# A change to a kernel

A Trainium2 kernel in raw Bass. Each change is traced through the code before it is run; then its result is given, and at the end why.

## The inputs

From the reference program:

~~~python
kernel_name = 'mk_adj_resnorm_d2_adj_r2_df4b3c'
_drawn_inputs = setup_inputs
def setup_inputs(seed: int=0):
    np.random.seed(seed)
    _w = jnp.asarray
    def _rec_inputs():
        import jax
        import jax.numpy as jnp
        _gk = jax.random.key(seed)
        x = -0.0002928 + 1 * jax.random.normal(jax.random.fold_in(_gk, 1), (4096, 256), jnp.float32)
        _a = jax.random.bernoulli(jax.random.fold_in(_gk, 2), 0.00195312, (4096, 4096))
        adj = _a.astype(jnp.int32)
        return (x, adj)
    x, adj = _rec_inputs()
    def _L0_gnn_setup():
        import jax, jax.numpy as jnp
        import numpy as np
        EPS = 1e-08
        key = jax.random.key(seed)
        k1, k2, k3 = jax.random.split(key, 3)
        N, IN_DIM, OUT_DIM = (4096, 256, 256)
        h = jax.random.normal(k1, (N, IN_DIM), dtype=jnp.float32)
        adj = jax.random.randint(k2, (N, N), 0, 2, dtype=jnp.int32)
        W = jax.random.normal(k3, (OUT_DIM, IN_DIM), dtype=jnp.float32) * (1.0 / np.sqrt(IN_DIM))
        return {'h': h, 'adj': adj, 'W': W}
    _L0_gnn_all = _L0_gnn_setup()
    _L0_gnn_in = {k: v for k, v in _L0_gnn_all.items() if k in ('W',)}
    del _L0_gnn_all
    def _L1_gnn_setup():
        import jax, jax.numpy as jnp
        import numpy as np
        N, D_IN, D_OUT = (4096, 256, 256)
        key = jax.random.key(seed)
        ks = jax.random.split(key, 8)
        scale_in = 1.0 / np.sqrt(D_IN)
        scale_cat = 1.0 / np.sqrt(2 * D_OUT)
        return {'x': jax.random.normal(ks[0], (N, D_IN), dtype=jnp.float32), 'adj': jax.random.randint(ks[1], (N, N), 0, 2, dtype=jnp.int32), 'W_self': jax.random.uniform(ks[2], (D_IN, D_OUT), jnp.float32, -scale_in, scale_in), 'b_self': jax.random.uniform(ks[3], (D_OUT,), jnp.float32, -scale_in, scale_in), 'W_nb': jax.random.uniform(ks[4], (D_IN, D_OUT), jnp.float32, -scale_in, scale_in), 'b_nb': jax.random.uniform(ks[5], (D_OUT,), jnp.float32, -scale_in, scale_in), 'W_comb': jax.random.uniform(ks[6], (2 * D_OUT, D_OUT), jnp.float32, -scale_cat, scale_cat), 'b_comb': jax.random.uniform(ks[7], (D_OUT,), jnp.float32, -scale_cat, scale_cat)}
    _L1_gnn_all = _L1_gnn_setup()
    _L1_gnn_in = {k: v for k, v in _L1_gnn_all.items() if k in ('W_self', 'b_self', 'W_nb', 'b_nb', 'W_comb', 'b_comb')}
    del _L1_gnn_all
    return {'x': x, 'adj': adj, 'L0_gnn_W': _L0_gnn_in['W'], 'L1_gnn_W_self': _L1_gnn_in['W_self'], 'L1_gnn_b_self': _L1_gnn_in['b_self'], 'L1_gnn_W_nb': _L1_gnn_in['W_nb'], 'L1_gnn_b_nb': _L1_gnn_in['b_nb'], 'L1_gnn_W_comb': _L1_gnn_in['W_comb'], 'L1_gnn_b_comb': _L1_gnn_in['b_comb']}
def setup_inputs(seed=0):
    import zlib
    import numpy as np
    out = dict(_drawn_inputs(seed))
    spreads = {}
    factors = {'L1_gnn_b_self': 6.224, 'L1_gnn_b_nb': 5.27, 'L1_gnn_b_comb': 3.169}
    for name, (base, spread) in spreads.items():
        noise = np.random.default_rng([zlib.crc32(name.encode()), seed]).standard_normal(out[name].shape)
        drawn = base * np.exp(spread * noise) if base else spread * noise
        out[name] = jnp.asarray(drawn.astype(out[name].dtype))
    for name, factor in factors.items():
        out[name] = (out[name] * factor).astype(out[name].dtype)
    return out
~~~

## The kernel

This version passes the check below. Parts that the changes do not touch are left out, as marked.

~~~python
import concourse.bass as bass
from concourse import mybir
from contextlib import ExitStack
import math
N, D, P = 4096, 256, 128
KD = D // P
NT = N // P
SUB = 4
SW = SUB * P
NS = N // SW
BITS = 8
NC = NT // BITS
UNITS = BITS // 2
UPS = NC * UNITS
QUARTER = N // 4
VW = 2 * D + 2
LOW = D + 2
# ... lines 18 to 21 left out
X1_SCALE = 2048.0
MASK_ONE = 2.0
EXP_BIAS = -1.0 + 13.0 * math.log(2.0)
def gnn_kernel(nc, x, adj, w0, w_self, b_self, w_nb, b_nb, w_comb, b_comb, out):
# ... lines 26 to 28 left out
    ds = bass.ds
    ctx = ExitStack()
    with ctx:
# ... lines 32 to 35 left out
        X = sb("X", [P, NT, D], f32)
        similar = sb("similar", [P, 2, KD, N], f16)
        values = sb("values", [P, NT, VW], f16)
# ... lines 39 to 48 left out
        M1 = sb("M1", [P, KD, D], f32)
        M2 = sb("M2", [P, KD, D], f32)
        bias = sb("bias", [P, D], f32)
        ident32 = sb("ident32", [P, P], f32)
# ... lines 53 to 56 left out
        bcol = sb("bcol", [P, 2 * KD], f32)
        norm2 = sb("norm2", [P, NT], f32)
        rnorm = sb("rnorm", [P, SUB], f32)
        mixed = sb("mixed", [P, SUB, D], f32)
# ... lines 61 to 71 left out
        stage = sb("stage", [P, SUB, D], f32)
        Wh = words[:, :, :, :].rearrange("p s c w -> p (s c w)").bitcast(f32).rearrange(
            "p (t d) -> p t d", d=D)
# ... lines 75 to 81 stand in the diff
        bcomb_in = wst[:, 6, :]
        bcast = wstT[:, 6:8, :].rearrange("p a (b n) -> p (a b) n", n=P)
        mask_flat = mask[:, :, :].rearrange("p b w -> p (b w)")
        xT = mask_flat[:, 0:4 * SW].bitcast(f32).rearrange("p (t k n) -> p t k n", t=SUB, k=KD)
        unit = mask_flat[:, 4 * SW:8 * SW].bitcast(f16).rearrange("p (h t d) -> p h t d", h=2, t=SUB)
# ... lines 87 to 92 stand in the diff
        feat = late[:, 2048:3072].rearrange("p (t d) -> p t d", d=D)
        result = late[:, 3072:4096].rearrange("p (t d) -> p t d", d=D)
# ... lines 95 to 101 stand in the diff
        consts, staged, ln_done = sem("consts"), sem("staged"), sem("layernorm_done")
        pool_step = sem("pool_step")
        w_t, w_tc = sem("w_transposed"), sem("w_copied")
        bc_done, fused, fused_copied = sem("bias_columns"), sem("weights_fused"), sem("fused_copied")
        xt_done, xt_copied = sem("x_transposed"), sem("x_copied")
        wh_done, wh_copied, sq_done = sem("wh_done"), sem("wh_copied"), sem("squares_done")
        n2_done, rn_done = sem("norm2_done"), sem("rnorm_done")
        unit_hi, unit_done = sem("unit_high"), sem("unit_done")
        ut_done, ut_copied = sem("unit_transposed"), sem("unit_copied")
# ... lines 111 to 120 left out
        sims, exps, highs, lows, masked, attended = (
            sem("sims"), sem("exps"), sem("highs"), sem("lows"), sem("masked"), sem("attended"))
# ... lines 123 to 126 left out
        x1_hi, x1_split = sem("x1_high"), sem("x1_split")
# ... lines 128 to 134 left out
        def since(eng, s, v):
            if not (isinstance(v, int) and v <= 0):
                eng.wait_ge(s, v)
        def pair_of(k):
            return UNITS - 1 - k % UNITS
# ... lines 140 to 143 left out
        def units_computed(s):
            return sum(1 for k in range(UNITS) if computed(s, k))
        def computed_before(s, c, k):
            return NC * sum(units_computed(i) for i in range(s)) + units_computed(s) * c + k
        def unit_at(s, c, k):
            return UPS * s + UNITS * c + k
        def quarter(tile, r):
            return 4 * tile + r + 1
        @block.sync
# ... lines 153 to 158 stand in the diff
                             adj[ds(tile * P, P), r * QUARTER:(r + 1) * QUARTER]).then_inc(adj_ready[r % 2], 16)
# ... lines 160 to 170 stand in the diff
                    since(sp, sims, unit_at(s, c, k) - 1)
                    sp.wait_ge(kept_done[s], 16 * NC * s)
                    sp.dma_start(mirror_in[:, k % 2, kk, :, :, :],
                                 kept[b, ds(c, 1), s, :, :, :, :].rearrange("o p t h n -> (o p) t h n")).then_inc(
                                     mirror_ready[b], 16)
            def keep_exps(s, c, k):
                for kk in computed(s, k):
                    b = 2 * pair_of(k) + kk
                    if b > s:
                        sp.wait_ge(lows, computed_before(s, c, k) + 1)
                        sp.dma_start(kept[s, :, b, :, ds(c, 1), :, :].rearrange("t p o h n -> p t (o h n)"),
                                     exps_split[:, k % 2, kk, :, :, :].rearrange("p t h n -> p t (h n)")).then_inc(
                                         kept_done[b], 16)
            def traffic(s, c):
                end = isinstance(c, int) and c == NC - 1
                for k in range(UNITS):
                    if k + 2 < UNITS:
# ... lines 188 to 192 left out
                    if s + 1 < NS and not (s + 2 == NS and end and k >= 2):
                        next_adj(SUB * (s + 1) + c, k)
# ... lines 195 to 199 left out
            def stage_x1(s):
                sp.dma_start(stage[:, :, :], X[:, ds(s * SUB, SUB), :]).then_inc(staged, 16)
            def store(s):
                sp.wait_ge(ln_done, NS + s + 1)
                sp.dma_start(out[ds(s * SW, SW), :].rearrange("(t p) d -> p t d", p=P),
                             result).then_inc(stored, 16)
            sp.wait_ge(ln_done, NS)
            stage_x1(0)
            with sp.Fori(1, NS) as s:
                sp.wait_ge(x1t_done, s)
# ... lines 210 to 212 left out
            sp.wait_ge(stored, 16 * NS)
        @block.gpsimd
        def _(pool):
# ... lines 216 to 221 left out
            for t, one in ((ident32, 1.0), (ident16, 1.0), (identb, 1.0), (diag2, MASK_ONE)):
                last = nc.gpsimd.affine_select(out=t[:], in_=t[:], compare_op=ALU.not_equal, fill=one, base=0,
                                               pattern=[[-1, P]], channel_multiplier=1)
            last.then_inc(consts, 1)
            with pool.Fori(0, NS) as g:
# ... lines 227 to 234 left out
            with pool.Fori(0, 2 * NS) as at:
                pool.wait_ge(var_done, at + 1)
# ... lines 237 to 239 left out
        def _(pe):
            pe.wait_ge(consts, 1)
            pe.wait_ge(w_in, 16 * 3)
            for i, w in enumerate((w0_in, wself_in, wnb_in)):
                for ko in range(KD):
                    for ki in range(KD):
# ... lines 246 to 263 stand in the diff
                for t in range(SUB):
                    for k in range(KD):
                        at = (t * KD + k) * P
                        last = nc.tensor.transpose(ps_flat[:, at:at + P],
                                                   stage[:, t, k * P:(k + 1) * P], ident32[:])
                last.then_inc(xt_done, 1)
            def project(g):
                pe.wait_ge(xt_copied, g + 1)
                since(pe, wh_copied, g)
                for t in range(SUB):
                    for k in range(KD):
                        last = nc.tensor.matmul(ps_flat[:, 1024 + t * D:1024 + (t + 1) * D], xT[:, t, k, :],
                                                w0T[:, k, :], start=(k == 0), stop=(k == KD - 1))
                last.then_inc(wh_done, 1)
            def transpose_unit(g):
                pe.wait_ge(unit_done, g + 1)
                since(pe, ut_copied, g)
                dst = ps_flat[:, 3072:4096].bitcast(f16)
                for h in range(2):
                    for k in range(KD):
                        for t in range(SUB):
                            at = (h * KD + k) * SW + t * P
# ... lines 286 to 292 stand in the diff
            with pe.Fori(1, NS - 1) as g:
                transpose_x(g + 1)
                project(g)
# ... lines 296 to 301 stand in the diff
                since(pe, masked, n - 1)
                for kk in mirrored(s, k):
                    b = 2 * pair_of(k) + kk
                    pe.wait_ge(mirror_ready[b], 16 * (NC * (s - b - 1) + c + 1))
                    dst = sim_ps[k % 2][:, kk * SW:(kk + 1) * SW].bitcast(f16)
                    for h in range(2):
                        for t in range(SUB):
                            at = h * SW + t * P
                            last = nc.tensor.transpose(dst[:, at:at + P], mirror_in[:, k % 2, kk, t, h, :], ident16[:])
                for kk in computed(s, k):
                    jb = NC * (2 * pair_of(k) + kk) + c
                    terms = [(hj, hi, d) for hj, hi in ((0, 0), (0, 1), (1, 0)) for d in range(KD)]
                    for i, (hj, hi, d) in enumerate(terms):
                        last = nc.tensor.matmul(sim_ps[k % 2][:, kk * SW:(kk + 1) * SW],
                                                similar[:, hj, d, ds(jb * P, P)],
                                                similar[:, hi, d, s * SW:(s + 1) * SW],
                                                start=(i == 0), stop=(i == len(terms) - 1))
                last.then_inc(sims, 1)
            def attend(s, c, k):
                n = unit_at(s, c, k)
                first = isinstance(c, int) and c == 0 and k == 0
                end = isinstance(c, int) and c == NC - 1 and k == UNITS - 1
                pe.wait_ge(masked, n + 1)
                if first:
                    since(pe, attn_read, s)
                for kk in range(2):
                    jb = NC * (2 * pair_of(k) + kk) + c
                    row = values[:, ds(jb, 1), :].rearrange("p o w -> p (o w)")
                    for t in range(SUB):
                        hi = Ph[:, k, kk, t * P:(t + 1) * P]
                        lo = Pl[:, k, kk, t * P:(t + 1) * P]
                        nc.tensor.matmul(out_ps[:, t, 0:D + 1], hi, row[:, 0:D + 1],
                                         start=first and kk == 0, stop=False, skip_group_check=True)
                        nc.tensor.matmul(out_ps[:, t, 0:D], hi, row[:, LOW:LOW + D],
                                         start=False, stop=False, skip_group_check=True)
                        last = nc.tensor.matmul(out_ps[:, t, 0:D + 1], lo, row[:, 0:D + 1],
                                                start=False, stop=end and kk == 1, skip_group_check=True)
# ... lines 339 to 361 stand in the diff
                    attend(s, 0, q - 2)
                with pe.Fori(1, NC) as c:
                    for q in range(UNITS):
                        similarities(s, c, q)
                        attend(s, c - 1 if q < 2 else c, (q - 2) % UNITS)
            for s in range(NS):
# ... lines 368 to 378 stand in the diff
                            at = (LOW if h else 0) + k * P
                            last = nc.tensor.matmul(ps[:, k, :],
                                                    x1s[:, ds(jb, 1), at:at + P].rearrange("p o n -> p (o n)"),
                                                    mask16[:, b, :],
                                                    start=first and b == 0 and h == 0,
                                                    stop=end and b == BITS - 1 and h == 1, skip_group_check=True)
                    last.then_inc(mask_used, 1)
            def transpose_x1(s):
                since(pe, x1t_copied, s)
                pe.wait_ge(staged, 16 * (NS + s + 1))
                for t in range(SUB):
                    for k in range(KD):
                        at = 1024 + (t * KD + k) * P
                        last = nc.tensor.transpose(
                            ps_flat[:, at:at + P],
                            stage[:, t, k * P:(k + 1) * P], ident32[:])
                last.then_inc(x1t_done, 1)
            def features(s):
                pe.wait_ge(x1t_copied, s + 1)
                pe.wait_ge(agg_copied, 2 * s + 2)
                since(pe, feat_sum, s)
                for t in range(SUB):
                    for k in range(KD):
                        nc.tensor.matmul(ps[:, 4 + t, 0:D], x1T[:, t, k, :], M1[:, k, :],
                                         start=(k == 0), stop=(k == KD - 1))
                    for k in range(KD):
                        last = nc.tensor.matmul(ps[:, 4 + t, D:2 * D], aggT[:, k, t * P:(t + 1) * P], M2[:, k, :],
                                                start=(k == 0), stop=(k == KD - 1))
                last.then_inc(feat_done, 1)
# ... lines 408 to 423 stand in the diff
                layer_tile(s, False)
            features(NS - 1)
        @block.scalar
        def _(act):
# ... lines 428 to 431 left out
            act.dma_start(wcomb_in, rows(w_comb)).then_inc(wc_in, 16)
            for i, b in enumerate((b_self, b_nb)):
                for k in range(KD):
                    act.dma_start(bcol[:, KD * i + k:KD * i + k + 1],
                                  b[k * P:(k + 1) * P].rearrange("(p o) -> p o", o=1)).then_inc(wc_in, 16)
# ... lines 437 to 445 stand in the diff
                nc.scalar.copy(wh, ps_flat[:, 1024:2048].rearrange("p (t d) -> p t d", d=D)).then_inc(wh_copied, 1)
                act.wait_ge(wh_copied, g + 1)
                for t in range(SUB):
                    last = nc.scalar.activation(sign_junk[:, t * D:(t + 1) * D],
                                                Wh[:, ds(g * SUB + t, 1), :].rearrange("p o d -> p (o d)"),
                                                ACT.Square, accum_out=norm2[:, ds(g * SUB + t, 1)])
                last.then_inc(sq_done, 1)
            def keep_unit(g):
                act.wait_ge(ut_done, g + 1)
                nc.scalar.copy(similar[:, :, :, ds(g * SW, SW)].rearrange("p h k n -> p (h k) n"),
                               ps_flat[:, 3072:4096].bitcast(f16).rearrange("p (a n) -> p a n", a=2 * KD)).then_inc(
                                   ut_copied, 1)
            def count_degree(tile, r, squared=None):
                act.wait_ge(bits_done, quarter(tile, r))
                act.wait_ge(sq_done, NS if squared is None else squared)
                since(act, deg_done, quarter(tile, r) - 1)
# ... lines 462 to 492 stand in the diff
                nc.scalar.activation(values[:, ds(g * SUB, SUB), 0:D], Wh[:, ds(g * SUB, SUB), :], ACT.Copy,
                                     scale=big[:, 2:3]).then_inc(vh_done, 1)
            def unit_exps(s, c, k):
# ... lines 496 to 499 left out
                z = sim_ps[k % 2][:, kks[0] * SW:2 * SW]
                act.wait_ge(sims, unit_at(s, c, k) + 1)
                nc.scalar.activation(z, z, ACT.Exp, bias=exp_bias[:], scale=1.0 / SIM_SCALE ** 2).then_inc(exps, 1)
                act.wait_ge(exps, f + 1)
                since(act, masked, unit_at(s, c, k) - 1)
                for sp_, cp in (((s, c),) if k >= 2 else ((s, c - 1),)):
                    if isinstance(cp, int) and cp < 0:
                        sp_, cp = s - 1, NC - 1
                    if sp_ >= 0:
                        for kk in computed(sp_, k + 2):
                            b = 2 * pair_of(k + 2) + kk
                            if b > sp_:
                                act.wait_ge(kept_done[b], 16 * (NC * sp_ + cp + 1))
                nc.scalar.copy(exps_split[:, k % 2, kks[0]:2, :, 0, :].rearrange("p k t n -> p (k t) n"),
                               z.rearrange("p (t n) -> p t n", n=P)).then_inc(highs, 1)
            def iteration(s, c):
                for k in range(UNITS):
                    unit_exps(s, c, k)
                    if s + 1 < NS:
                        count_degree(SUB * (s + 1) + c, k)
            for s in range(NS):
                act.wait_ge(words_t, s + 1)
                if s == 0:
                    act.wait_ge(vl_done, NS)
                nc.scalar.copy(words[:, s, :, :].rearrange("p c w -> p (c w)"), word_ps).then_inc(words_stored, 1)
# ... lines 525 to 530 stand in the diff
                nc.scalar.mul(aggT[:, 0, :], ps[:, 0, :], 1.0 / (MASK_ONE * X1_SCALE)).then_inc(agg_copied, 1)
                act.wait_ge(x1t_done, s + 1)
                nc.scalar.copy(x1T, ps_flat[:, 1024:2048].rearrange("p (t k n) -> p t k n", t=SUB, k=KD)).then_inc(
                    x1t_copied, 1)
# ... lines 535 to 549 stand in the diff
                since(dve, wh_done, g)
                nc.vector.tensor_copy(xT, ps_flat[:, 0:1024].rearrange("p (t k n) -> p t k n", t=SUB, k=KD)).then_inc(
                    xt_copied, 1)
            def guard_norms(g):
                dve.wait_ge(sq_done, g + 1)
                since(dve, unit_done, g)
                nc.vector.tensor_scalar(rnorm[:], norm2[:, ds(g * SUB, SUB)], EPS_SIM, 1.0 / SIM_SCALE ** 2,
                                        ALU.add, ALU.mult).then_inc(n2_done, 1)
            def split_units(g):
                dve.wait_ge(rn_done, g + 1)
                since(dve, ut_done, g)
                for t in range(SUB):
                    row = Wh[:, ds(g * SUB + t, 1), :].rearrange("p o d -> p (o d)")
                    last = nc.vector.tensor_scalar(unit[:, 0, t, :], row, rnorm[:, t:t + 1], None, ALU.mult)
                last.then_inc(unit_hi, 1)
                dve.wait_ge(unit_hi, g + 1)
                for t in range(SUB):
                    row = Wh[:, ds(g * SUB + t, 1), :].rearrange("p o d -> p (o d)")
                    last = nc.vector.scalar_tensor_tensor(unit[:, 1, t, :], row, rnorm[:, t:t + 1],
                                                          unit[:, 0, t, :], ALU.mult, ALU.subtract)
                last.then_inc(unit_done, 1)
            def pack(tile, r):
                m = quarter(tile, r)
                dve.wait_ge(adj_ready[r % 2], 16 * (2 * tile + r // 2) + 16)
                since(dve, deg_done, m - 2)
                since(dve, pairs_done, m - 2)
                for i in range(2):
                    last = nc.vector.tensor_scalar(bits[:, r % 2, i * SW:(i + 1) * SW],
                                                   adj_in[:, r % 2, i * SW:(i + 1) * SW],
                                                   0, float(2 ** (2 * r + i)), ALU.is_gt, ALU.mult)
                last.then_inc(bits_done, 1)
                dve.wait_ge(bits_done, m)
                since(dve, sums_done, 3 * tile + r - 1)
                nc.vector.tensor_tensor(out=pair[:, r % 2, :], in0=bits[:, r % 2, 0:SW],
                                        in1=bits[:, r % 2, SW:2 * SW], op=ALU.add).then_inc(pairs_done, 1)
                dve.wait_ge(pairs_done, m)
            def add_pair(s, t, r):
                tile = SUB * s + t
                if r == 0:
                    return
                if r == 1:
                    since(dve, words_t, s)
                row = row_words[:, ds(t, 1), :].rearrange("p o w -> p (o w)")
                if r > 1:
                    dve.wait_ge(sums_done, 3 * tile + r - 1)
# ... lines 595 to 600 stand in the diff
                split_units(g)
            def group_and_words(g):
                copy_xt(g + 1)
                for r in range(4):
                    pack(g - (NS - SUB - 1), r)
                    add_pair(0, g - (NS - SUB - 1), r)
                    if r == 1:
                        guard_norms(g)
                split_units(g)
            group_and_words(NS - SUB - 1)
            with dve.Fori(NS - SUB, NS - 1) as g:
# ... lines 612 to 617 stand in the diff
            nc.vector.tensor_scalar(big[:, 0:1], big[:, 0:1], EPS_SIM, None, ALU.add).then_inc(max_done, 1)
            dve.wait_ge(scale_done, 1)
            nc.vector.tensor_scalar(big[:, 2:3], big[:, 2:3], VAL_TOP, None, ALU.mult)
            nc.vector.tensor_scalar(big[:, 3:4], big[:, 3:4], 1.0 / VAL_TOP, None, ALU.mult).then_inc(vscale_done, 1)
            dve.wait_ge(vscale_done, 1)
            with dve.Fori(0, NS) as g:
                dve.wait_ge(vh_done, g + 1)
                nc.vector.scalar_tensor_tensor(values[:, ds(g * SUB, SUB), LOW:LOW + D], Wh[:, ds(g * SUB, SUB), :],
                                               big[:, 2:3], values[:, ds(g * SUB, SUB), 0:D],
                                               ALU.mult, ALU.subtract).then_inc(vl_done, 1)
            def unpack(s, c):
                since(dve, masked, UPS * s + UNITS * c)
                w = words[:, s, ds(c, 1), :].rearrange("p a w -> p (a w)")
                for b in range(BITS):
# ... lines 632 to 634 left out
                dve.wait_ge(unpacked, NC * s + c + 1)
                own = mask16[:, s, ds(c * P, P)]
                nc.vector.tensor_tensor(out=own, in0=own, in1=diag2[:], op=ALU.max).then_inc(diag_done, 1)
                dve.wait_ge(diag_done, NC * s + c + 1)
            def unit_low(s, c, k):
# ... lines 640 to 645 left out
                nc.vector.tensor_tensor(out=split[:, :, 1, :], in0=z, in1=split[:, :, 0, :],
                                        op=ALU.subtract).then_inc(lows, 1)
            def unit_mask(s, c, k):
# ... lines 649 to 667 left out
                last.then_inc(masked, 1)
            def read_attention(s):
                dve.wait_ge(attended, UPS * (s + 1))
                since(dve, attn_read, s)
                since(dve, ln_done, s)
                nc.vector.reciprocal(rsum[:], out_ps[:, :, D]).then_inc(rs_done, 1)
                dve.wait_ge(rs_done, s + 1)
                nc.vector.tensor_scalar(rsum[:], rsum[:], big[:, 3:4], None, ALU.mult).then_inc(rs_scaled, 1)
                dve.wait_ge(rs_scaled, s + 1)
                for t in range(SUB):
                    row = X[:, ds(SUB * s + t, 1), :].rearrange("p o d -> p (o d)")
                    last = nc.vector.scalar_tensor_tensor(mixed[:, t, :], out_ps[:, t, 0:D], rsum[:, t:t + 1], row,
                                                          ALU.mult, ALU.add)
                last.then_inc(attn_read, 1)
            def moments_of(tiles, at):
# ... lines 683 to 686 left out
                dve.wait_ge(st_done, at + 1)
                even, odd = stats[:, :, 0:3], stats[:, :, 3:6]
                nc.vector.tensor_tensor(out=mean_sum[:], in0=even[:, :, 1], in1=odd[:, :, 1], op=ALU.add)
                nc.vector.tensor_tensor(out=mean_gap[:], in0=even[:, :, 1], in1=odd[:, :, 1], op=ALU.subtract)
                nc.vector.tensor_tensor(out=squares[:], in0=even[:, :, 2], in1=odd[:, :, 2],
                                        op=ALU.add).then_inc(parts_done, 1)
                dve.wait_ge(parts_done, 2 * at + 1)
                nc.vector.tensor_scalar(mean[:], mean_sum[:], 0.5, None, ALU.mult)
                nc.vector.tensor_tensor(out=gap2[:], in0=mean_gap[:], in1=mean_gap[:], op=ALU.mult)
                nc.vector.tensor_scalar(squares[:], squares[:], 1.0 / D, EPS_LN, ALU.mult, ALU.add).then_inc(
                    parts_done, 1)
                dve.wait_ge(parts_done, 2 * at + 2)
                nc.vector.scalar_tensor_tensor(rstd[:], gap2[:], 0.25, squares[:], ALU.mult, ALU.add).then_inc(
                    var_done, 1)
            def normalise(dst, tiles, at):
                dve.wait_ge(rstd_done, at + 1)
                for t in range(SUB):
                    last = nc.vector.tensor_scalar(dst(t), tiles(t), mean[:, t:t + 1], rstd[:, t:t + 1],
                                                   ALU.subtract, ALU.mult)
                last.then_inc(ln_done, 1)
            def x_tile(s):
                return lambda t: X[:, ds(SUB * s + t, 1), :].rearrange("p o d -> p (o d)")
            def mixed_tile(t):
                return mixed[:, t, :]
            def iteration(s, c, finish):
# ... lines 712 to 724 stand in the diff
                    if finish and k == 3:
                        normalise(x_tile(s - 1), mixed_tile, s - 1)
            for s in range(NS):
                dve.wait_ge(words_stored, s + 1)
                iteration(s, 0, s > 0)
                with dve.Fori(1, NC) as c:
                    iteration(s, c, False)
            def unpack_late(s, c, begin):
                w = words[:, ds(s, 1), ds(c, 1), :].rearrange("p o a w -> p (o a w)")
                for b in range(BITS):
                    if not begin:
                        dve.wait_ge(mask_used, BITS * (NC * s + c - 1) + b + 1)
                    nc.vector.tensor_scalar(mask[:, b, :], w, 14 - b, 0x4000,
                                            ALU.logical_shift_left, ALU.bitwise_and).then_inc(mask_ready, 1)
            dve.wait_ge(deg_done, 4 * NT)
            nc.vector.tensor_reduce(out=rdeg[:], in_=degree[:], op=ALU.add, axis=AX.X).then_inc(deg_sum, 1)
            dve.wait_ge(deg_sum, 1)
            nc.vector.tensor_scalar(rdeg[:], rdeg[:], 1.0, None, ALU.max).then_inc(deg_max, 1)
            dve.wait_ge(deg_max, 1)
# ... lines 744 to 761 stand in the diff
                nc.vector.tensor_scalar(aggT[:, 1, :], ps[:, 1, :], 1.0 / (MASK_ONE * X1_SCALE), None,
                                        ALU.mult).then_inc(agg_copied, 1)
            def finish_features(s):
                dve.wait_ge(feat_done, s + 1)
                since(dve, ln_done, NS + s)
                nc.vector.tensor_tensor(out=feat, in0=ps[:, 4:8, 0:D],
                                        in1=bias[:].rearrange("p (o d) -> p o d", o=1).broadcast_to([P, SUB, D]),
                                        op=ALU.add).then_inc(feat_b, 1)
                dve.wait_ge(feat_b, s + 1)
                for t in range(SUB):
                    last = nc.vector.scalar_tensor_tensor(feat[:, t, :], ps[:, 4 + t, D:2 * D],
                                                          rdeg[:, ds(SUB * s + t, 1)], feat[:, t, :],
                                                          ALU.mult, ALU.add)
                last.then_inc(feat_sum, 1)
                dve.wait_ge(feat_sum, s + 1)
                nc.vector.scalar_tensor_tensor(feat, feat, 0.0, X[:, ds(SUB * s, SUB), :],
                                               ALU.max, ALU.add).then_inc(feat_res, 1)
                dve.wait_ge(feat_res, s + 1)
                moments_of(lambda t: feat[:, t, :], NS + s)
                since(dve, stored, 16 * s)
                normalise(lambda t: result[:, t, :], lambda t: feat[:, t, :], NS + s)
# ... lines 783 to 792 stand in the diff
                layer_tile(s, False)
            finish_features(NS - 1)
_INS = ['x', 'adj', 'L0_gnn_W', 'L1_gnn_W_self', 'L1_gnn_b_self', 'L1_gnn_W_nb', 'L1_gnn_b_nb',
# ... lines 796 to 811 left out
~~~

## The check

Each version is built for the chip and then run in the instruction-level simulator with its race detector on. The run must end, and the outputs must be finite and agree with the reference within bounds. A version can fail by a data race, a semaphore race, a deadlock, NaN or inf, wrong values, a read of memory that it has not written, or a refusal by the build. The simulator fills memory that was never written with NaN and refuses most reads of bytes that still belong to an earlier tile.

## Change 1, to the kernel above

~~~diff
--- before.py
+++ after.py
@@ -75,7 +75,7 @@
         wst = Ph[:, :, :, :].rearrange("p q k w -> p (q k w)").bitcast(f32).rearrange(
             "p (a d) -> p a d", d=D)
         w0_in, wself_in, wnb_in, wcomb_in = (
-            wst[:, 0:2, :], wst[:, 2:4, :], wst[:, 4:6, :], values[:, 0:4, 0:2 * D].bitcast(f32))
+            wst[:, 0:2, :], wst[:, 2:4, :], wst[:, 4:6, :], mixed[:, :, :])
         wstT = Pl[:, :, :, :].rearrange("p q k w -> p (q k w)").bitcast(f32).rearrange(
             "p (a d) -> p a d", d=D)
         w0T, wselfT, wnbT = wstT[:, 0:2, :], wstT[:, 2:4, :], wstT[:, 4:6, :]
@@ -87,6 +87,8 @@
         mask16 = mask_flat.bitcast(f16).rearrange("p (b w) -> p b w", w=SW)
         mask_pairs = mask_flat.bitcast(f16).rearrange("p (q w) -> p q w", w=2 * SW)
         x1s = values
+        Xc = X[:, :, :].rearrange("p (b c) d -> p c b d", c=NC)
+        x1c = x1s[:, :, :].rearrange("p (b c) d -> p c b d", c=NC)
         late = similar[:, :, :, :].rearrange("p h k n -> p (h k n)").bitcast(f32)
         aggT = late[:, 0:1024].rearrange("p (k n) -> p k n", k=KD)
         x1T = late[:, 1024:2048].rearrange("p (t k n) -> p t k n", t=SUB, k=KD)
@@ -95,7 +97,7 @@
         ps = ctx.enter_context(nc.psum_tensor("ps", [P, 8, 512], f32))
         ps_flat = ps[:, :, :].rearrange("p b w -> p (b w)")
         sim_ps = [ps_flat[:, 0:1024], ps_flat[:, 1024:2048]]
-        word_ps = sim_ps[0].bitcast(bf16)
+        word_ps = sim_ps[1].bitcast(bf16)
         out_ps = ps[:, 4:8, :]
         kept = nc.dram_tensor("kept_exps", (NS, NC, NS, P, SUB, 2, P), f16, kind="Internal").ap()
         x_first, x_rest, w_in, wc_in = sem("x_first"), sem("x_rest"), sem("w_in"), sem("wc_in")
@@ -153,6 +155,7 @@
         def _(sp):
             xv = x.rearrange("(t p) d -> p t d", p=P)
             sp.dma_start(X[:, 0:SUB, :], xv[:, 0:SUB, :]).then_inc(x_first, 16)
+            sp.dma_start(stage[:, :, :], xv[:, 0:SUB, :]).then_inc(staged, 16)
             sp.dma_start(X[:, SUB:NT, :], xv[:, SUB:NT, :]).then_inc(x_rest, 16)
             def load_adj(tile, r):
                 sp.dma_start(adj_in[:, r % 2, :],
@@ -160,11 +163,20 @@
             def next_adj(tile, r):
                 sp.wait_ge(bits_done, quarter(tile, r))
                 load_adj(tile if r < 2 else tile + 1, (r + 2) % 4)
+            def stage_x(g):
+                since(sp, xt_done, g)
+                sp.dma_start(stage[:, :, :], X[:, ds(g * SUB, SUB), :]).then_inc(staged, 16)
             load_adj(0, 0)
             load_adj(0, 1)
-            with sp.Fori(0, SUB) as t:
+            sp.wait_ge(x_rest, 16)
+            with sp.Fori(1, NS - SUB + 1) as g:
+                stage_x(g)
+            with sp.Fori(0, SUB - 1) as t:
+                stage_x(t + (NS - SUB + 1))
                 for r in range(4):
                     next_adj(t, r)
+            for r in range(4):
+                next_adj(SUB - 1, r)
             def load_mirror(s, c, k):
                 for kk in mirrored(s, k):
                     b = 2 * pair_of(k) + kk
@@ -246,18 +258,6 @@
                         last = nc.tensor.transpose(ps[:, i, ki * D + ko * P:ki * D + (ko + 1) * P],
                                                    w[:, ko, ki * P:(ki + 1) * P], ident32[:])
             last.then_inc(w_t, 1)
-            pe.wait_ge(w_tc, 1)
-            pe.wait_ge(wc_in, 16 * 6)
-            pe.wait_ge(bc_done, 1)
-            for i, wT in enumerate((wselfT, wnbT)):
-                for kd in range(KD):
-                    for km in range(KD):
-                        nc.tensor.matmul(ps[:, 3 + i, kd * D:(kd + 1) * D], wT[:, km, kd * P:(kd + 1) * P],
-                                         wcomb_in[:, KD * i + km, :], start=(km == 0), stop=(km == KD - 1))
-            for k in range(2 * KD):
-                last = nc.tensor.matmul(ps[:, 5, 0:D], bcast[:, k, :], wcomb_in[:, k, :],
-                                        start=(k == 0), stop=(k == 2 * KD - 1))
-            last.then_inc(fused, 1)
             def transpose_x(g):
                 since(pe, xt_copied, g)
                 pe.wait_ge(staged, 16 * g + 16)
@@ -286,7 +286,7 @@
                             last = nc.tensor.transpose(dst[:, at:at + P], unit[:, h, t, k * P:(k + 1) * P],
                                                        ident16[:])
                 last.then_inc(ut_done, 1)
-            pe.wait_ge(fused_copied, 2)
+            pe.wait_ge(w_tc, 2)
             transpose_x(0)
             transpose_x(1)
             project(0)
@@ -296,6 +296,19 @@
                 transpose_unit(g - 1)
             project(NS - 1)
             transpose_unit(NS - 2)
+            pe.wait_ge(wh_copied, NS)
+            pe.wait_ge(w_tc, 1)
+            pe.wait_ge(wc_in, 16 * 6)
+            pe.wait_ge(bc_done, 1)
+            for i, wT in enumerate((wselfT, wnbT)):
+                for kd in range(KD):
+                    for km in range(KD):
+                        nc.tensor.matmul(ps[:, 4 + i, kd * D:(kd + 1) * D], wT[:, km, kd * P:(kd + 1) * P],
+                                         wcomb_in[:, KD * i + km, :], start=(km == 0), stop=(km == KD - 1))
+            for k in range(2 * KD):
+                last = nc.tensor.matmul(ps[:, 3, 0:D], bcast[:, k, :], wcomb_in[:, k, :],
+                                        start=(k == 0), stop=(k == 2 * KD - 1))
+            last.then_inc(fused, 1)
             transpose_unit(NS - 1)
             def similarities(s, c, k):
                 n = unit_at(s, c, k)
@@ -339,23 +352,26 @@
                 last.then_inc(attended, 1)
             def transpose_words(s):
                 pe.wait_ge(sums_done, 3 * SUB * (s + 1))
-                since(pe, masked, UPS * s - 1)
+                since(pe, masked, UPS * s)
                 for t in range(SUB):
                     for c in range(NC):
                         last = nc.tensor.transpose(word_ps[:, c * SW + t * P:c * SW + (t + 1) * P],
                                                    row_words[:, t, c * P:(c + 1) * P], identb[:])
                 last.then_inc(words_t, 1)
             def attention_tile(s, begin):
+                if begin:
+                    pe.wait_ge(ut_copied, NS)
+                else:
+                    attend(s - 1, NC - 1, UNITS - 2)
+                similarities(s, 0, 0)
+                if begin:
+                    pe.wait_ge(fused_copied, 2)
                 transpose_words(s)
                 if begin:
-                    pe.wait_ge(ut_copied, NS)
                     pe.wait_ge(vl_done, NS)
                 else:
-                    attend(s - 1, NC - 1, UNITS - 2)
+                    attend(s - 1, NC - 1, UNITS - 1)
                 pe.wait_ge(words_stored, s + 1)
-                similarities(s, 0, 0)
-                if not begin:
-                    attend(s - 1, NC - 1, UNITS - 1)
                 similarities(s, 0, 1)
                 for q in range(2, UNITS):
                     similarities(s, 0, q)
@@ -368,11 +384,15 @@
                 attention_tile(s, s == 0)
             for k in (UNITS - 2, UNITS - 1):
                 attend(NS - 1, NC - 1, k)
-            def aggregate(s, c):
+            def aggregate(s, c, begin):
                 first = isinstance(c, int) and c == 0
                 end = isinstance(c, int) and c == NC - 1
+                if begin:
+                    pe.wait_ge(x1_split, 1 if first else c + 2)
                 for b in range(BITS):
                     pe.wait_ge(mask_ready, BITS * (NC * s + c) + b + 1)
+                    if begin and first and b == BITS - 1:
+                        pe.wait_ge(x1_split, 2)
                     for k in range(KD):
                         for h in range(2):
                             jb = NC * b + c
@@ -408,16 +428,12 @@
             def layer_tile(s, begin):
                 if not begin:
                     pe.wait_ge(agg_copied, 2 * s)
-                else:
-                    pe.wait_ge(x1_split, 1)
-                aggregate(s, 0)
+                aggregate(s, 0, begin)
                 if not begin:
                     features(s - 1)
-                else:
-                    pe.wait_ge(x1_split, NC)
                 with pe.Fori(1, NC - 1) as c:
-                    aggregate(s, c)
-                aggregate(s, NC - 1)
+                    aggregate(s, c, begin)
+                aggregate(s, NC - 1, begin)
                 transpose_x1(s)
             layer_tile(0, True)
             with pe.Fori(1, NS) as s:
@@ -437,9 +453,6 @@
             act.dma_start(bcomb_in, b_comb.rearrange("(o d) -> o d", o=1).broadcast_to([P, D])).then_inc(wc_in, 16)
             act.wait_ge(w_t, 1)
             nc.scalar.copy(wstT[:, 2:6, :], ps[:, 1:3, :].rearrange("p i (k d) -> p (i k) d", k=KD)).then_inc(w_tc, 1)
-            act.wait_ge(fused, 1)
-            nc.scalar.copy(M1[:, :, :], ps[:, 3, :].rearrange("p (k d) -> p k d", k=KD))
-            nc.scalar.copy(M2[:, :, :], ps[:, 4, :].rearrange("p (k d) -> p k d", k=KD)).then_inc(fused_copied, 1)
             def keep_wh(g):
                 act.wait_ge(wh_done, g + 1)
                 wh = Wh[:, ds(g * SUB, SUB), :]
@@ -462,31 +475,20 @@
                 nc.scalar.activation(sign_junk[:], bits[:, r % 2, :], ACT.Sign,
                                      accum_out=degree[:, ds(tile, 1), r:r + 1].rearrange("p o h -> p (o h)")
                                      ).then_inc(deg_done, 1)
-            def stage_x(g):
-                since(act, xt_done, g)
-                act.dma_start(stage[:, :, :], X[:, ds(g * SUB, SUB), :]).then_inc(staged, 16)
-            act.wait_ge(x_first, 16)
-            stage_x(0)
-            act.wait_ge(x_rest, 16)
-            stage_x(1)
-            stage_x(2)
             keep_wh(0)
             with act.Fori(1, NS - SUB - 1) as g:
-                stage_x(g + 2)
                 keep_wh(g)
                 keep_unit(g - 1)
-            with act.Fori(NS - SUB - 1, NS - 2) as g:
-                stage_x(g + 2)
+            with act.Fori(NS - SUB - 1, NS - 1) as g:
                 keep_wh(g)
                 keep_unit(g - 1)
                 for r in range(4):
                     count_degree(g - (NS - SUB - 1), r, g + 1)
-            keep_wh(NS - 2)
-            keep_unit(NS - 3)
-            for r in range(4):
-                count_degree(SUB - 1, r, NS - 1)
             keep_wh(NS - 1)
             keep_unit(NS - 2)
+            act.wait_ge(fused, 1)
+            nc.scalar.copy(M1[:, :, :], ps[:, 4, :].rearrange("p (k d) -> p k d", k=KD))
+            nc.scalar.copy(M2[:, :, :], ps[:, 5, :].rearrange("p (k d) -> p k d", k=KD)).then_inc(fused_copied, 1)
             keep_unit(NS - 1)
             act.wait_ge(vscale_done, 1)
             with act.Fori(0, NS) as g:
@@ -525,6 +527,15 @@
                 iteration(s, 0)
                 with act.Fori(1, NC) as c:
                     iteration(s, c)
+            def high_x1(c, b0, b1):
+                nc.scalar.mul(x1c[:, c, b0:b1, 0:D], Xc[:, c, b0:b1, :], X1_SCALE).then_inc(x1_hi, 1)
+            act.wait_ge(attended, UPS * NS)
+            act.wait_ge(ln_done, NS - 1)
+            high_x1(0, 0, BITS - 1)
+            act.wait_ge(ln_done, NS)
+            high_x1(0, BITS - 1, BITS)
+            for c in range(1, NC):
+                high_x1(c, 0, BITS)
             with act.Fori(0, NS) as s:
                 act.wait_ge(mask_used, BITS * NC * (s + 1))
                 since(act, feat_done, s)
@@ -535,15 +546,7 @@
         @block.vector
         def _(dve):
             dve.wait_ge(w_t, 1)
-            nc.vector.tensor_copy(w0T, ps[:, 0, :].rearrange("p (k d) -> p k d", k=KD))
-            dve.wait_ge(wc_in, 16 * 6)
-            dve.wait_ge(consts, 1)
-            for k in range(2 * KD):
-                last = nc.vector.tensor_scalar(bcast[:, k, :], ident32[:], 0.0, bcol[:, k:k + 1], ALU.mult, ALU.add)
-            last.then_inc(bc_done, 1)
-            dve.wait_ge(fused, 1)
-            nc.vector.tensor_tensor(out=bias[:], in0=ps[:, 5, 0:D], in1=bcomb_in, op=ALU.add).then_inc(
-                fused_copied, 1)
+            nc.vector.tensor_copy(w0T, ps[:, 0, :].rearrange("p (k d) -> p k d", k=KD)).then_inc(w_tc, 1)
             nc.vector.memset(values[:, :, D:D + 2], 1.0)
             def copy_xt(g):
                 dve.wait_ge(xt_done, g + 1)
@@ -595,6 +598,11 @@
                 nc.vector.tensor_tensor(out=row, in0=pair[:, 0, :] if r == 1 else row, in1=pair[:, r % 2, :],
                                         op=ALU.add).then_inc(sums_done, 1)
             copy_xt(0)
+            dve.wait_ge(wc_in, 16 * 6)
+            dve.wait_ge(consts, 1)
+            for k in range(2 * KD):
+                last = nc.vector.tensor_scalar(bcast[:, k, :], ident32[:], 0.0, bcol[:, k:k + 1], ALU.mult, ALU.add)
+            last.then_inc(bc_done, 1)
             with dve.Fori(0, NS - SUB - 1) as g:
                 copy_xt(g + 1)
                 guard_norms(g)
@@ -612,6 +620,9 @@
                 group_and_words(g)
             guard_norms(NS - 1)
             split_units(NS - 1)
+            dve.wait_ge(fused, 1)
+            nc.vector.tensor_tensor(out=bias[:], in0=ps[:, 3, 0:D], in1=bcomb_in, op=ALU.add).then_inc(
+                fused_copied, 1)
             dve.wait_ge(sq_done, NS)
             nc.vector.tensor_reduce(out=big[:, 0:1], in_=norm2[:], op=ALU.max, axis=AX.X).then_inc(top_done, 1)
             dve.wait_ge(top_done, 1)
@@ -712,13 +723,12 @@
                 unpack(s, c)
                 for k in range(UNITS):
                     unit_low(s, c, k)
+                    if finish and k == 0:
+                        read_attention(s - 1)
                     if s + 1 < NS:
                         pack(SUB * (s + 1) + c, k)
+                        add_pair(s + 1, c, k)
                     unit_mask(s, c, k)
-                    if s + 1 < NS:
-                        add_pair(s + 1, c, k)
-                    if finish and k == 0:
-                        read_attention(s - 1)
                     if finish and k == 1:
                         dve.wait_ge(attn_read, s)
                         moments_of(mixed_tile, s - 1)
@@ -744,18 +754,19 @@
             nc.vector.reciprocal(rdeg[:], rdeg[:]).then_inc(rdeg_done, 1)
             dve.wait_ge(masked, UPS * NS)
             unpack_late(0, 0, True)
+            def low_x1(c, b0, b1, at):
+                dve.wait_ge(x1_hi, at)
+                nc.vector.scalar_tensor_tensor(x1c[:, c, b0:b1, LOW:LOW + D], Xc[:, c, b0:b1, :], X1_SCALE,
+                                               x1c[:, c, b0:b1, 0:D], ALU.mult, ALU.subtract).then_inc(x1_split, 1)
             read_attention(NS - 1)
+            low_x1(0, 0, BITS - 1, 1)
             dve.wait_ge(attn_read, NS)
             moments_of(mixed_tile, NS - 1)
             normalise(x_tile(NS - 1), mixed_tile, NS - 1)
             dve.wait_ge(ln_done, NS)
-            Xc = X[:, :, :].rearrange("p (b c) d -> p c b d", c=NC)
-            x1c = x1s[:, :, :].rearrange("p (b c) d -> p c b d", c=NC)
-            for c in range(NC):
-                nc.vector.tensor_scalar(x1c[:, c, :, 0:D], Xc[:, c, :, :], X1_SCALE, None, ALU.mult).then_inc(x1_hi, 1)
-                dve.wait_ge(x1_hi, c + 1)
-                nc.vector.scalar_tensor_tensor(x1c[:, c, :, LOW:LOW + D], Xc[:, c, :, :], X1_SCALE,
-                                               x1c[:, c, :, 0:D], ALU.mult, ALU.subtract).then_inc(x1_split, 1)
+            low_x1(0, BITS - 1, BITS, 2)
+            for c in range(1, NC):
+                low_x1(c, 0, BITS, 2 + c)
             def keep_aggregate(s):
                 dve.wait_ge(mask_used, BITS * NC * (s + 1))
                 since(dve, feat_done, s)
@@ -783,10 +794,11 @@
             def layer_tile(s, begin):
                 if not begin:
                     unpack_late(s, 0, False)
-                with dve.Fori(1, NC) as c:
-                    unpack_late(s, c, False)
+                unpack_late(s, 1, False)
                 if not begin:
                     finish_features(s - 1)
+                with dve.Fori(2, NC) as c:
+                    unpack_late(s, c, False)
                 keep_aggregate(s)
             layer_tile(0, True)
             with dve.Fori(1, NS) as s:
~~~

### Trace

1. The hunks, in order.
 - `wcomb_in` moves from `values[:, 0:4, 0:2 * D]` to `mixed`.
 - `Xc`, `x1c` are defined earlier.
 - `word_ps` moves from `sim_ps[0]` (banks 0-1) to `sim_ps[1]` (banks 2-3).
 - SP fills `stage` for group 0 from DRAM and takes over `stage_x`; semaphores `x_first`, `x_rest`, `staged`, `xt_done`.
 - PE weight fusion moves behind `transpose_unit(NS - 2)`, to banks 4, 5 and 3; `w_tc` now reaches 2.
 - `attention_tile` is reordered; `transpose_words` waits for `masked` at `UPS * s`.
 - `aggregate` gets `begin` and its own `x1_split` waits.
 - ACT loses `stage_x` and the `x_first`/`x_rest` waits; the M1/M2 copies move late; `high_x1` is added.
 - DVE moves `bcast`, `bias`, `add_pair` and `read_attention`, splits x1 by `low_x1`, and reorders `layer_tile`.

2. Weights. `mixed` is [P, 4, 256] f32, the shape that `wcomb_in[:, KD * i + km, :]` indexes. Its first later writer is `read_attention(0)`, on DVE after DVE's `wait_ge(fused, 1)`. The early `memset` of `values[:, :, D:D + 2]` no longer meets a weight load. `wc_in` gets 1 + 4 + 1 DMAs, 96, and both waiters ask for 96. `bcast` fills `wstT[:, 6:8]`, disjoint from `w0T` and ACT's `2:6`. `w_tc` gets one from ACT and one from DVE; the wait for 2 needs both, and the later wait for 1 is already met. Closed.

3. PSUM of the fusion. Does bank 3 still hold Wh? `project` writes columns 1024-2047, banks 2-3; `pe.wait_ge(wh_copied, NS)` covers the last ACT read. Banks 4 and 5 have no user in the group phase, and `transpose_unit` uses 6-7. In each bank the kd=0 group ends before kd=1 starts, so the cleared bits harm no open sum. ACT waits `fused` after `keep_unit(NS - 2)`, DVE after `split_units(NS - 1)`. PE needs only `wh_copied` 8, `wc_in` and `bc_done`, all raised earlier in those streams. `transpose_unit(NS - 1)` does not need `fused_copied`. No cycle.

4. SP staging. NS = 8, SUB = 4. Group 0 comes from DRAM; the first Fori gives g = 1..4, the second t = 0..2 gives g = 5, 6, 7: eight increments of 16, so PE's later `16 * (NS + s + 1)` still fits. `stage_x(g)` waits `xt_done` g, so only one load of `stage` is in flight. At t = 0, `stage_x(5)` precedes `next_adj(0, r)`, which needs `pack(0, r)` in DVE group 3, which of the staging needs only `copy_xt(4)`. At t = 1, `stage_x(6)` needs `xt_done` 6, which needs `copy_xt(4)` and staged group 5. At t = 2, `stage_x(7)` needs `copy_xt(5)`, in DVE group 4, which `stage_x(5)` feeds. Group 6 needs `stage_x(7)` and adjacency that `next_adj(2, r)` loads. No deadlock.

5. Who orders the X load? Two writes: `sp.dma_start(X[:, 0:SUB, :], ...).then_inc(x_first, 16)` and the `x_rest` load of tiles 4-31. SP waits `x_rest` before `stage_x(1)`, and that reaches PE through `staged` and DVE through `xt_done`. For `x_first`, the only printed wait was ACT's `act.wait_ge(x_first, 16)`, now removed. Formerly ACT then issued `stage_x(0)`, which carried the order on. Group 0 now reads DRAM directly, so its `staged` says nothing about `X[:, 0:SUB, :]`.

6. First access to those bytes: `read_attention(0)` on DVE reads `X[:, ds(SUB * s + t, 1), :]` for tiles 0-3. Its waits are `attended`, `rs_done`, `rs_scaled`. The attended chain goes back to PE, ACT, DVE and SP's `x_rest` and `staged`. Can the later DMAs on the SP queue vouch for the earlier one? The Trainium skill's page "DMA: Bandwidth & Descriptors" says completion is not FIFO per issuing engine, and that the ordering an author has is the completion semaphore. A strongly ordered increment does cover earlier writes of the same SDMA engine, and both X loads have 128 partitions outermost, so in silicon terms they would use the same 16 engines and the later full count would in practice cover the first. The same page says, though, that placing two DMAs on one queue is no substitute for the wait. Whether the detector credits that queue order is not printed. `normalise(x_tile(0), ...)` later writes the same tiles, again with no wait on `x_first`. This suspicion stays open and leans to a race.

7. Words in banks 2-3. For s ≥ 1, `masked` at 16s retires unit 16s - 1, the last user of `sim_ps[1]`. `similarities(s, 0, 0)` writes banks 0-1 and needs `masked` 16s - 1. ACT copies words before `unit_exps(s, 0, 0)`; PE waits `words_stored` before `similarities(s, 0, 1)`. For s = 0, `fused_copied` 2 covers DVE's bank 3 read and the attention banks 4-5. Closed.

8. DVE's earlier `read_attention(s - 1)` stands before `unit_mask(s, 0, 0)` and needs `attended` 16s. PE issues `attend(s - 1, 3, 3)` after `transpose_words(s)`, which needs `sums_done` 12(s + 1) and `masked` 16s, both from the previous DVE iteration. `similarities(s, 0, 2)` needs `masked` 16s + 1, later on both sides. No cycle. `add_pair` follows `pack`, which ends in `wait_ge(pairs_done, m)`; its `words_t` wait is for s + 1, already reached.

9. x1 split. ACT writes `values` after `attended` 128, so no matmul still reads them. `ln_done` 7 covers blocks b = 0..6, `ln_done` 8 covers b = 7. `x1_hi` runs 1, 2, then 3, 4, 5; `low_x1` asks 1, 2, 2 + c. PE asks 1, then 2 at b = 7, then c + 2 = 3, 4, 5. DVE's `low_x1(0, 0, 7, 1)` stands before `normalise(NS - 1)`, but ACT's first part needs only `ln_done` 7. Closed.

10. Late loop. `unpack_late(s, 1, False)` waits `mask_used` of `aggregate(s, 0)`, which PE issues before `features(s - 1)`. `finish_features(s - 1)` then gets `feat_done` s, and trips 2, 3 follow. For s = 0, `s` itself is an integer. Closed.

11. Ranking. Counts, banks and wait cycles close. What remains is `X[:, 0:SUB, :]`: its completion semaphore is raised and no printed line waits for it, while DVE reads and rewrites the tiles. Several producers here have one semaphore per in-flight slot (`adj_ready[r % 2]`, `kept_done[b]`), which fits a model where queue order counts for nothing. An unprinted wait on `x_first`, or a detector that credits the queue, would let the version pass. The forecast is a data race between the `x_first` load and `read_attention(0)`.

Verdict before the run: it fails with a data race (chance of passing: 36 in 100).

### Result

The version passed the check.

## Why change 1 passed

A near version failed with a data race:

~~~text
PsumBankConflict: PSUM bank conflict (core 0): PE WRITE(ps) and the earlier DVE READ(ps) both use PSUM bank 3, partitions 0-31, and nothing orders them: the earlier instruction is DVE instruction #147 and engine PE is only synchronized with DVE instructions through #146.
Prior Instruction I-8526 : DVE TensorTensor wait:S[weights_fused]>=1 out=[dt.float32@bias_set:[[256, 128], [1, 256]]] in=[dt.float32@ps_set+1536:[[4096, 128], [1, 256]], dt.float32@Ph_set+1536:[[2048, 128], [1, 256]]] op=AluOpType.add  update:S[fused_copied]++1
[cut]
~~~

From that version to this one:

~~~diff
--- before.py
+++ after.py
@@ -365,7 +365,8 @@
                     attend(s - 1, NC - 1, UNITS - 2)
                 similarities(s, 0, 0)
+                if begin:
+                    pe.wait_ge(fused_copied, 2)
                 transpose_words(s)
                 if begin:
-                    pe.wait_ge(fused_copied, 2)
                     pe.wait_ge(vl_done, NS)
                 else:
~~~

The easiest place to break is bank 3. After the change it serves `project`, then the bias sum `ps[:, 3, 0:D]`, then the words, since `word_ps = sim_ps[1].bitcast(bf16)` covers banks 2-3.

DVE reads the bias sum after `dve.wait_ge(fused, 1)` and then raises `fused_copied`. In `attention_tile(0, True)` PE runs `pe.wait_ge(fused_copied, 2)` before `transpose_words(s)`. The count 2 needs both the ACT increment after M1/M2 and the DVE one.

No earlier wait does this work. `ut_copied` at NS comes from ACT, whose M1/M2 copies stand before `keep_unit(NS - 1)`, so it orders those ACT reads, of banks 4 and 5, but not the DVE read of bank 3. `sums_done` at 12 is raised by DVE before the bias add. `similarities(0, 0, 0)` writes only banks 0-1, so it may precede the wait.

The near version moves that wait behind `transpose_words(s)`. Its message names DVE #147, reading `ps_set+1536`, which is bank 3 (1536 / 512), with PE synchronized only through #146. The PE instruction is cut off; it is likely a word transpose. The rule comes from the message, and the PSUM skill page agrees: two engines may not use one bank and quadrant at once.

On a chip. No chip run of this version is shown, and a pass in the simulator leaves that open.

The trace in hindsight. Steps 6 and 11 went wrong, and step 5 in its last clause: on the reading given below, the full `staged` count of group 0, whose DMA is issued after the `x_first` load, covers that load too. Step 6 noted that both X loads would use the same 16 engines, then set this aside because "the same page says, though, that placing two DMAs on one queue is no substitute for the wait".

That warning concerns a DMA that reads what an earlier one wrote, where no full completion count is awaited. Here `sp.wait_ge(x_rest, 16)` is awaited. The DMA page says each increment lands only after every earlier write of its SDMA engine, and both loads have 128 partitions outermost, so all 16 engines take part in each. On that reading the full `x_rest` count covers `X[:, 0:SUB, :]`, and `stage_x` carries the order on. This is the likely reason no race was reported; an unprinted wait on `x_first` is not excluded, and no run separates the two.

Step 11's appeal to `adj_ready[r % 2]` proved nothing: one semaphore per in-flight slot fits a detector that credits queue order as well as one that does not. Step 7 did close the bank 3 risk correctly, with the line that the near version moves.

To carry over. When a PSUM bank gets a new use, check for each engine that last read it whether a wait stands before the first new write: here `wh_copied` at NS covered ACT's read of Wh in bank 3, but only `fused_copied` covered DVE's read of the bias sum. When a DMA's own wait is removed, check whether the full count of a later DMA on the same queue and the same SDMA engines is still awaited; here that is the likely cover, not a proven one.
